# A change to a kernel

A Trainium2 kernel in raw Bass. Each change is traced through the code before it is run; then its result is given, and at the end why.

## The inputs

From the reference program:

~~~python
kernel_name = 'mk_dlrm_tower_d1_rec_r8_270b8a'
~~~

The reference program's inputs, by name, type and shape:

~~~text
dense_ctx: float32 [2048, 16]
ids: int32 [2048, 27]
tbl_0: float32 [12500, 128]
tbl_1: float32 [1250, 128]
tbl_2: float32 [1250, 128]
tbl_3: float32 [125000, 128]
tbl_4: float32 [1250, 128]
tbl_5: float32 [1000, 128]
tbl_6: float32 [12500, 128]
tbl_7: float32 [1250, 128]
tbl_8: float32 [1250, 128]
tbl_9: float32 [12500, 128]
tbl_10: float32 [1250, 128]
tbl_11: float32 [1000, 128]
tbl_12: float32 [12500, 128]
tbl_13: float32 [12500, 128]
tbl_14: float32 [1250, 128]
tbl_15: float32 [1000, 128]
tbl_16: float32 [12500, 128]
tbl_17: float32 [1000, 128]
tbl_18: float32 [1000, 128]
tbl_19: float32 [12500, 128]
tbl_20: float32 [1250, 128]
tbl_21: float32 [12500, 128]
tbl_22: float32 [1250, 128]
tbl_23: float32 [1250, 128]
tbl_24: float32 [1000, 128]
tbl_25: float32 [1000, 128]
tbl_26: float32 [1000, 128]
W_top1: float32 [367, 512]
b_top1: float32 [512]
W_top2: float32 [512, 256]
b_top2: float32 [256]
W_top3: float32 [256, 1]
~~~

## The kernel

This version passes the check below.

~~~python
import numpy as np
SAMPLES, DIM, FEATURES, DENSE = 2048, 128, 27, 16
TILE, TILES_PER_SLAB = 128, 4
SLAB = TILE * TILES_PER_SLAB
SLABS = SAMPLES // SLAB
GROUPS, GROUP = 4, 32
HALF = GROUP // 2
PICKED_ROWS = {5: 1000, 11: 1000, 15: 1000, 17: 1000, 18: 1000, 24: 1000, 25: 1000, 26: 1000}
PICKED = list(PICKED_ROWS)
GATHERED = [f for f in range(FEATURES) if f not in PICKED]
NP, NG = len(PICKED), len(GATHERED)
ORDER = GATHERED + PICKED
CHUNK = 125
CHUNKS = [PICKED_ROWS[f] // CHUNK for f in PICKED]
FIRST = [sum(CHUNKS[:k]) for k in range(NP)]
ALL = sum(CHUNKS)
SHIFTS = (FEATURES - 1) // 2
WRAPPED = FEATURES + SHIFTS
PARTS = 3
ANCHORS = FEATURES // PARTS
PAIRS = ANCHORS * SHIFTS
DENSE_IN = [8, 8, 0]
PART_ROWS = [PAIRS + d for d in DENSE_IN]
H1, H2 = 512, 256
H1C, H2C = H1 // 128, H2 // 128
PER_BANK = 4
BANKFULS = [GATHERED[a:a + PER_BANK] for a in range(0, NG, PER_BANK)]
NB = len(BANKFULS)
RING = 7
RAW = 2
RAW_SIZE = max(CHUNKS) * DIM
LAST_PIECES = [(0, 2), (2, 3), (3, 4)]
MLP = H1C + H2C + 1
TRIPS = [(s, 0, TILES_PER_SLAB) for s in range(SLABS - 1)] + [(SLABS - 1, a, b) for a, b in LAST_PIECES]
WHOLE = SLABS - 1
TURN, PICK, DOTS, LAYER = range(4)
def turn(tile, *banks):
    return [(TURN, tile, j) for j in banks]
def pick_of(*features):
    return [(PICK, 0, k) for k in features]
def dots_of(tile, *halves):
    return [(DOTS, tile, h) for h in halves]
def layer_of(*results, piece=None):
    return [(LAYER, piece, m) for m in results]
BANKS = range(NB)
BEFORE = -1
FIRST_STEPS = (turn(1, 0, 1) + dots_of(0, 0, 1) + turn(1, 2, 3, 4) + pick_of(0) + dots_of(1, 0, 1) + pick_of(1)
               + turn(2, *BANKS) + pick_of(2) + dots_of(2, 0) + pick_of(3) + dots_of(2, 1) + pick_of(4)
               + turn(3, *BANKS) + pick_of(5, 6) + dots_of(3, 0) + pick_of(7) + dots_of(3, 1))
STEPS = (turn(0, 0, 1) + pick_of(0) + turn(0, 2, 3, 4) + pick_of(1) + dots_of(0, 0, 1) + layer_of(0)
         + turn(1, 0, 1) + layer_of(1) + turn(1, 2, 3, 4) + pick_of(2) + dots_of(1, 0) + pick_of(3) + dots_of(1, 1)
         + turn(2, 0, 1) + layer_of(2) + turn(2, 2, 3, 4) + pick_of(4) + dots_of(2, 0) + layer_of(3) + pick_of(5)
         + dots_of(2, 1)
         + turn(3, 0, 1) + layer_of(4) + turn(3, 2, 3, 4) + pick_of(6) + dots_of(3, 0) + pick_of(7) + dots_of(3, 1)
         + layer_of(5, 6))
LAST_STEPS = (turn(0, *BANKS) + dots_of(0, 0, 1) + layer_of(0, 1)
              + turn(1, 0, 1) + layer_of(2) + turn(1, 2, 3, 4) + layer_of(3) + dots_of(1, 0) + layer_of(4)
              + dots_of(1, 1) + layer_of(5, 6)
              + turn(2, *BANKS) + dots_of(2, 0, 1) + layer_of(0, 1, 2, 3, 4, 5, piece=0)
              + turn(3, *BANKS) + layer_of(6, piece=0) + dots_of(3, 0, 1) + layer_of(*range(MLP), piece=1)
              + layer_of(*range(MLP), piece=2))
EARLY = 2
def first_layer_rows():
    rows = []
    dense = FEATURES * (FEATURES - 1) // 2
    for part in range(PARTS):
        for i in range(part * ANCHORS, (part + 1) * ANCHORS):
            for k in range(1, SHIFTS + 1):
                a, b = sorted((ORDER[i], ORDER[(i + k) % FEATURES]))
                rows.append(b * (b - 1) // 2 + a)
        rows += range(dense, dense + DENSE_IN[part])
        dense += DENSE_IN[part]
    return rows
def dense_by_trip(dense):
    tiles = dense.reshape(SLABS, TILES_PER_SLAB, GROUPS, GROUP, DENSE)
    return np.concatenate([tiles[s, a:b].transpose(3, 1, 0, 2).reshape(DENSE, -1) for s, a, b in TRIPS], axis=1)
def constants():
    ident = np.eye(128, dtype=np.float32)
    row_of = np.concatenate([n * np.arange(CHUNK)[:, None] + np.arange(n)[None, :] for n in CHUNKS], axis=1)
    spread = np.repeat(np.eye(NP, dtype=np.float32)[:, :, None], CHUNK, axis=2).reshape(NP, NP * CHUNK)
    return ident, row_of.astype(np.float32), np.ascontiguousarray(spread)
def build(nc, ids, picked_ids, tables, denseT, w1, b1, w2, b2, w3, ident_in, row_of_in, spread_in, out):
    from contextlib import ExitStack
    import concourse.bass as bass
    from concourse import mybir
    from concourse.alu_op_type import AluOpType as ALU
    F32, F16, F32R, I32, U32 = mybir.dt.float32, mybir.dt.float16, mybir.dt.float32r, mybir.dt.int32, mybir.dt.uint32
    ACT = mybir.ActivationFunctionType
    grams = nc.dram_tensor("grams", [FEATURES, WRAPPED, SLAB], F32, kind="Internal").ap()
    last_grams = [nc.dram_tensor(f"last_grams{i}", [FEATURES, WRAPPED, (b - a) * TILE], F32, kind="Internal").ap()
                  for i, (a, b) in enumerate(LAST_PIECES)]
    Q = SLAB // GROUPS
    ctx = ExitStack()
    with ctx:
        def sb(name, shape, dt=F32):
            return ctx.enter_context(nc.sbuf_tensor(name, shape, dt))
        def pb(name):
            return ctx.enter_context(nc.psum_tensor(name, [128, 512], F32))
        def sem(name):
            return ctx.enter_context(nc.semaphore(name))
        ident = sb("ident", [128, 128])
        row_of = sb("row_of", [CHUNK, ALL])
        spread = sb("spread", [NP, NP * CHUNK], F16)
        pids = sb("pids", [NP, SAMPLES], F16)
        index = sb("index", [128, TILES_PER_SLAB, FEATURES], I32)
        rows = sb("rows", [128, 2, NG, DIM])
        hi = sb("hi", [CHUNK, ALL * DIM], F32R)
        lo = sb("lo", [CHUNK, ALL * DIM], F32R)
        onehot = sb("onehot", [CHUNK, RING, SLAB], F32R)
        pickedT = sb("pickedT", [128, 2, NP, SLAB])
        eT = sb("eT", [128, TILE, FEATURES])
        z = sb("z", [128, FEATURES, Q])
        raw = z[:, :, :].rearrange("p j q -> p (j q)")
        zT = sb("zT", [max(PART_ROWS), PARTS, SLAB])
        w1s = sb("w1s", [max(PART_ROWS), PARTS, H1])
        w2s = sb("w2s", [128, H1C, H2])
        w3s = sb("w3s", [128, H2C])
        b1s = sb("b1s", [128, H1C])
        b2s = sb("b2s", [128, H2C])
        h1 = sb("h1", [128, H1C, SLAB])
        h2 = sb("h2", [128, H2C, SLAB])
        ys = sb("ys", [1, SLAB])
        spread_raw = zT[0:NP, :, :].rearrange("p a b -> p (a b)")[:, 0:NP * CHUNK]
        near = h2[0:CHUNK, :, :]
        pids_raw = h1[0:NP, :, :].rearrange("p a b -> p (a b)").bitcast(I32)
        turned = [pb(f"turned{k}") for k in range(2)]
        idb = [pb(f"idb{k}") for k in range(2)]
        pick = pb("pick")
        dots = [pb(f"dots{k}") for k in range(2)]
        layer = pb("layer")
        first_banks = [pick, layer]
        index_loaded = [sem(f"index_loaded{t}") for t in range(TILES_PER_SLAB)]
        gathered = [sem(f"gathered{k}") for k in range(2)]
        ident_loaded = sem("ident_loaded")
        small_loaded = sem("small_loaded")
        weights_loaded = sem("weights_loaded")
        raw_loaded = [sem(f"raw_loaded{k}") for k in range(RAW)]
        hi_split, lo_split = sem("hi_split"), sem("lo_split")
        ids_ready, ids_near, dots_cleared = sem("ids_ready"), sem("ids_near"), sem("dots_cleared")
        turned_filled, turned_copied = sem("turned_filled"), sem("turned_copied")
        vector_turned_copied = sem("vector_turned_copied")
        idb_filled = sem("idb_filled")
        onehot_ready, onehot_used = sem("onehot_ready"), sem("onehot_used")
        pick_copied, picked_placed = sem("pick_copied"), sem("picked_placed")
        dots_filled, dots_copied = sem("dots_filled"), sem("dots_copied")
        grams_stored, zT_loaded = sem("grams_stored"), sem("zT_loaded")
        layer_filled, layer_copied = sem("layer_filled"), sem("layer_copied")
        y_stored, table_in = sem("y_stored"), sem("table_in")
        waited = sem("waited")
        def raw_of(k):
            return raw[0:CHUNK, (k % RAW) * RAW_SIZE:(k % RAW) * RAW_SIZE + CHUNKS[k] * DIM]
        def table_of(k):
            return slice(FIRST[k] * DIM, (FIRST[k] + CHUNKS[k]) * DIM)
        def layer_place(trip, m):
            if not isinstance(trip, int) or trip < WHOLE:
                return layer, slice(0, SLAB)
            _, t0, t1 = TRIPS[trip]
            return [layer, pick, idb[0], idb[1]][(MLP * (trip - WHOLE) + m) % 4], slice(t0 * TILE, t1 * TILE)
        def shared(t, j):
            m = NB * t + j + 1
            return NB * TILES_PER_SLAB * WHOLE + (m + 1) // 2, m // 2
        def used_before(i):
            return i - RING if i >= RING else max(j for j in range(ALL) if j % RING == i) - ALL
        GRAM_STORES, ZT_LOADS = 2 * GROUPS, PARTS + 2
        block = ctx.enter_context(nc.Block())
        @block.gpsimd
        def _(pool):
            def slab(s, first):
                for t in range(TILES_PER_SLAB):
                    n = s * TILES_PER_SLAB + t
                    pool.wait_ge(index_loaded[t], 16 * (s + 1))
                    if not (first and t < 2):
                        pool.wait_ge(turned_filled, NB * (n - 1))
                    pool.sem_inc(waited, 1)
                    for a, f in enumerate(GATHERED):
                        pool.indirect_dma_start(
                            rows[:, t % 2, a, :], None, tables[f],
                            bass.IndirectOffsetOnAxis(ap=index[:, t, f:f + 1].bitcast(U32), axis=0),
                        ).then_inc(gathered[t % 2], 16)
            slab(0, True)
            with pool.Fori(1, SLABS) as s:
                slab(s, False)
        @block.sync
        def _(sp):
            by_tile = ids.rearrange("(n p) f -> p n f", p=TILE)
            tables_by_row = [tables[f].rearrange("(p c) d -> p (c d)", c=c) for f, c in zip(PICKED, CHUNKS)]
            for t in range(TILES_PER_SLAB):
                sp.dma_start(index[:, t, :], by_tile[:, t, :]).then_inc(index_loaded[t], 16)
                if t < RAW:
                    sp.dma_start(raw_of(t), tables_by_row[t]).then_inc(raw_loaded[t], 16)
            for k in range(RAW, NP):
                sp.wait_ge(hi_split, k - RAW + 1)
                sp.wait_ge(lo_split, k - RAW + 1)
                sp.dma_start(raw_of(k), tables_by_row[k]).then_inc(raw_loaded[k % RAW], 16)
            at = 0
            for part, r in enumerate(PART_ROWS):
                sp.dma_start(w1s[0:r, part, :], w1[at:at + r, :]).then_inc(weights_loaded, 16)
                at += r
            sp.dma_start(w2s[:, :, :], w2.rearrange("(c p) n -> p c n", p=128)).then_inc(weights_loaded, 16)
            sp.dma_start(w3s[:, :], w3).then_inc(weights_loaded, 16)
            sp.dma_start(b1s[:, :], b1).then_inc(weights_loaded, 16)
            sp.dma_start(b2s[:, :], b2).then_inc(weights_loaded, 16)
            def next_indices(s):
                for t in range(TILES_PER_SLAB):
                    sp.wait_ge(gathered[t % 2], 16 * NG * (2 * s + t // 2 + 1))
                    sp.sem_inc(waited, 1)
                    sp.dma_start(index[:, t, :], by_tile[:, bass.ds((s + 1) * TILES_PER_SLAB + t, 1), :]
                                 .rearrange("p n f -> p (n f)")).then_inc(index_loaded[t], 16)
            def pairs_to_partitions(trip, first):
                whole = not isinstance(trip, int) or trip < WHOLE
                s, t0, t1 = (trip, 0, TILES_PER_SLAB) if whole else TRIPS[trip]
                sp.wait_ge(dots_copied, 2 * (TILES_PER_SLAB * s + t1))
                sp.sem_inc(waited, 1)
                if not first:
                    sp.wait_ge(zT_loaded, 16 * ZT_LOADS * trip)
                to = grams if whole else last_grams[trip - WHOLE]
                n = (t1 - t0) * TILE
                each = n // GROUPS
                for g in range(GROUPS):
                    for at, width in ((0, FEATURES), (FEATURES, SHIFTS)):
                        sp.dma_start(to[:, at:at + width, g * each:(g + 1) * each],
                                     z[g * 32:g * 32 + FEATURES, 0:width, t0 * GROUP:t1 * GROUP])\
                          .then_inc(grams_stored, 16)
                if not first:
                    sp.wait_ge(layer_filled, MLP * ((trip if whole else WHOLE) - 1) + H1C)
                    sp.sem_inc(waited, 1)
                at = 0
                cols = slice(t0 * TILE, t1 * TILE)
                for part, d in enumerate(DENSE_IN):
                    if d:
                        sp.dma_start(zT[PAIRS:PAIRS + d, part, cols], denseT[at:at + d, bass.ds(s * SLAB + t0 * TILE, n)])\
                          .then_inc(zT_loaded, 16)
                        at += d
                sp.wait_ge(grams_stored, 16 * GRAM_STORES * (trip + 1))
                for part in range(PARTS):
                    i = part * ANCHORS
                    src = bass.AP(to.tensor, (i * WRAPPED + i + 1) * n, [[(WRAPPED + 1) * n, ANCHORS], [n, SHIFTS], [1, n]])
                    sp.dma_start(zT[0:PAIRS, part, cols], src).then_inc(zT_loaded, 16)
            def store_y(trip):
                whole = not isinstance(trip, int) or trip < WHOLE
                s, t0, t1 = (trip, 0, TILES_PER_SLAB) if whole else TRIPS[trip]
                sp.wait_ge(layer_copied, MLP * (trip + 1))
                sp.sem_inc(waited, 1)
                dst = out[bass.ds(s * SLAB + t0 * TILE, (t1 - t0) * TILE), :]
                sp.dma_start(dst.rearrange("(t g q) o -> o g t q", g=GROUPS, q=GROUP),
                             ys[:, t0 * TILE:t1 * TILE].rearrange("o (g t q) -> o g t q", g=GROUPS, q=GROUP))\
                  .then_inc(y_stored, 16)
            next_indices(0)
            pairs_to_partitions(0, True)
            with sp.Fori(1, SLABS - 1) as s:
                next_indices(s)
                pairs_to_partitions(s, False)
                store_y(s - 1)
            pairs_to_partitions(WHOLE, False)
            store_y(WHOLE - 1)
            for trip in range(WHOLE + 1, len(TRIPS)):
                pairs_to_partitions(trip, False)
                store_y(trip - 1)
            store_y(len(TRIPS) - 1)
            sp.wait_ge(y_stored, 16 * len(TRIPS))
        @block.scalar
        def _(act):
            for dst, src in ((row_of[:, :], row_of_in), (spread_raw, spread_in), (pids_raw, picked_ids)):
                act.dma_start(dst, src).then_inc(small_loaded, 16)
            act.dma_start(ident[:, :], ident_in).then_inc(ident_loaded, 16)
            act.wait_ge(dots_cleared, 1)
            nc.scalar.copy(ys[:, 0:1], dots[0][0:1, 0:1]).then_inc(table_in, 1)
            def copy_turned(s, t, j, first):
                n = s * TILES_PER_SLAB + t
                if j < 2 and not (first and t == 0):
                    act.wait_ge(dots_filled, 2 * n)
                act.wait_ge(turned_filled, NB * n + j + 1)
                a, fs = j * PER_BANK, len(BANKFULS[j])
                nc.scalar.copy(eT[:, :, a:a + fs].rearrange("p b f -> p f b"),
                               turned[(NB * t + j) % 2][:, 0:fs * TILE].rearrange("p (f b) -> p f b", f=fs))\
                  .then_inc(turned_copied, 1)
            def place_picked(s, t):
                act.wait_ge(pick_copied, NP * (s + 1))
                nc.scalar.copy(eT[:, :, NG:FEATURES].rearrange("p b f -> p f b"),
                               pickedT[:, bass.ds(s % 2, 1), :, t * TILE:(t + 1) * TILE]
                               .rearrange("p o f b -> p (o f) b")).then_inc(picked_placed, 1)
            def copy_pick(s, k, bank):
                act.wait_ge(onehot_used, ALL * s + FIRST[k] + CHUNKS[k])
                nc.scalar.copy(pickedT[:, bass.ds(s % 2, 1), k, :].rearrange("p o b -> p (o b)"), bank[:, :])\
                  .then_inc(pick_copied, 1)
            def copy_layer(trip, m):
                act.wait_ge(layer_filled, MLP * trip + m + 1)
                bank, cols = layer_place(trip, m)
                src = bank[:, 0:cols.stop - cols.start]
                if m < H1C:
                    op = nc.scalar.activation(h1[:, m, cols], src, ACT.Relu, bias=b1s[:, m:m + 1])
                elif m < H1C + H2C:
                    op = nc.scalar.activation(h2[:, m - H1C, cols], src, ACT.Relu, bias=b2s[:, m - H1C:m - H1C + 1])
                else:
                    if not isinstance(trip, int) or trip > 0:
                        act.wait_ge(y_stored, 16 * (trip if not isinstance(trip, int) or trip < WHOLE else WHOLE))
                    op = nc.scalar.copy(ys[:, cols], src[0:1, :])
                op.then_inc(layer_copied, 1)
            def copy_dots(s, t, h, first):
                if t == 0 and h == 0 and not first:
                    act.wait_ge(grams_stored, 16 * GRAM_STORES * s)
                act.wait_ge(dots_filled, 2 * (s * TILES_PER_SLAB + t) + h + 1)
                q = t % TILES_PER_SLAB * GROUP + h * HALF
                nc.scalar.copy(z[:, :, q:q + HALF].rearrange("p j q -> p q j"),
                               dots[h][:, 0:HALF * FEATURES].rearrange("p (q j) -> p q j", q=HALF))\
                  .then_inc(dots_copied, 1)
            def slab(s, steps, first, last=False):
                for kind, at, x in steps:
                    if kind == TURN and last:
                        if (NB * at + x) % 2 == 0:
                            copy_turned(s, at, x, first)
                    elif kind == TURN:
                        copy_turned(s, at, x, first)
                        if x == 0:
                            place_picked(s, at)
                    elif kind == PICK:
                        copy_pick(s + 1, x, pick)
                    elif kind == DOTS:
                        copy_dots(s, at, x, first)
                    elif at is None:
                        copy_layer(s - 1, x)
                    else:
                        copy_layer(WHOLE + at, x)
            def copy_ids(k):
                act.wait_ge(idb_filled, k + 1)
                if k >= 2:
                    act.wait_ge(onehot_ready, FIRST[k - 1])
                nc.scalar.copy(near[:, k % 2, :], idb[k % 2][0:CHUNK, :]).then_inc(ids_near, 1)
            def split_high(k):
                act.wait_ge(raw_loaded[k % RAW], 16 * (k // RAW + 1))
                nc.scalar.copy(hi[:, table_of(k)], raw_of(k)).then_inc(hi_split, 1)
            split_high(0)
            copy_ids(0)
            split_high(1)
            copy_ids(1)
            for k in range(NP):
                copy_pick(0, k, first_banks[k % 2])
                if k == EARLY:
                    for j in BANKS:
                        copy_turned(0, 0, j, True)
                if k + 2 < NP:
                    copy_ids(k + 2)
                    split_high(k + 2)
            place_picked(0, 0)
            act.wait_ge(weights_loaded, 16 * (PARTS + 4))
            slab(0, FIRST_STEPS, True)
            with act.Fori(1, SLABS - 1) as s:
                slab(s, STEPS, False)
            slab(SLABS - 1, LAST_STEPS, False, last=True)
        @block.vector
        def _(dve):
            for d in dots:
                nc.vector.memset(d[:, :], 0.0).then_inc(dots_cleared, 1)
            dve.wait_ge(small_loaded, 48)
            nc.vector.tensor_copy(spread[:, :], spread_raw).then_inc(ids_ready, 1)
            nc.vector.tensor_copy(pids[:, :], pids_raw).then_inc(ids_ready, 1)
            def one_hots(s, k, first):
                if first:
                    dve.wait_ge(ids_near, k + 1)
                    spread_out = near[:, k % 2, :]
                else:
                    dve.wait_ge(idb_filled, NP * s + k + 1)
                    spread_out = idb[k % 2][0:CHUNK, :]
                for i in range(FIRST[k], FIRST[k] + CHUNKS[k]):
                    if not (first and i < RING):
                        dve.wait_ge(onehot_used, ALL * s + used_before(i) + 1)
                    nc.vector.tensor_scalar(onehot[:, i % RING, :], spread_out, row_of[:, i:i + 1], None,
                                            ALU.is_equal).then_inc(onehot_ready, 1)
            for k in range(NP):
                dve.wait_ge(hi_split, k + 1)
                nc.vector.tensor_tensor(lo[:, table_of(k)], raw_of(k), hi[:, table_of(k)].bitcast(F32),
                                        ALU.subtract).then_inc(lo_split, 1)
                one_hots(0, k, True)
            with dve.Fori(1, SLABS) as s:
                for k in range(NP):
                    one_hots(s, k, False)
            for t in range(TILES_PER_SLAB):
                dve.wait_ge(dots_filled, 2 * (TILES_PER_SLAB * WHOLE + t))
                if t == 0:
                    dve.wait_ge(pick_copied, NP * SLABS)
                nc.vector.tensor_copy(eT[:, :, NG:FEATURES].rearrange("p b f -> p f b"),
                                      pickedT[:, WHOLE % 2, :, t * TILE:(t + 1) * TILE]).then_inc(picked_placed, 1)
                for j in BANKS:
                    if (NB * t + j) % 2 == 1:
                        dve.wait_ge(turned_filled, NB * (TILES_PER_SLAB * WHOLE + t) + j + 1)
                        a, fs = j * PER_BANK, len(BANKFULS[j])
                        nc.vector.tensor_copy(eT[:, :, a:a + fs].rearrange("p b f -> p f b"),
                                              turned[1][:, 0:fs * TILE].rearrange("p (f b) -> p f b", f=fs))\
                          .then_inc(vector_turned_copied, 1)
        @block.tensor
        def _(pe):
            def turn_rows(s, t, j, first, last=False):
                n = s * TILES_PER_SLAB + t
                if j == 0:
                    pe.wait_ge(gathered[t % 2], 16 * NG * (2 * s + t // 2 + 1))
                if last and NB * t + j >= 2:
                    by_scalar, by_vector = shared(t, j - 2)
                    if (NB * t + j) % 2 == 0:
                        pe.wait_ge(turned_copied, by_scalar)
                    else:
                        pe.wait_ge(vector_turned_copied, by_vector)
                elif not (first and t == 0 and j < 2):
                    pe.wait_ge(turned_copied, NB * n + j - 1)
                for c in range(len(BANKFULS[j])):
                    op = nc.tensor.transpose(turned[(NB * t + j) % 2][:, c * TILE:(c + 1) * TILE],
                                             rows[:, t % 2, j * PER_BANK + c, :], ident[:, :])
                op.then_inc(turned_filled, 1)
            def spread_ids(s, k, first):
                if not (first and k < 2):
                    pe.wait_ge(onehot_ready, ALL * s + (FIRST[k - 1] if k >= 2 else 0))
                    pe.sem_inc(waited, 1)
                nc.tensor.matmul(idb[k % 2][0:CHUNK, :], spread[:, k * CHUNK:(k + 1) * CHUNK],
                                 pids[:, bass.ds(s * SLAB, SLAB)], start=True, stop=True).then_inc(idb_filled, 1)
            def pick_feature(s, k, bank, first):
                if k + 1 < NP:
                    spread_ids(s, k + 1, first)
                if not first or k >= 2:
                    pe.wait_ge(pick_copied, k - 1 if first else NP * s + k)
                if first:
                    pe.wait_ge(lo_split, k + 1)
                for c in range(CHUNKS[k]):
                    i = FIRST[k] + c
                    pe.wait_ge(onehot_ready, ALL * s + i + 1)
                    part = slice(i * DIM, (i + 1) * DIM)
                    nc.tensor.matmul(bank[:, :], hi[:, part], onehot[:, i % RING, :], start=c == 0, stop=False)
                    nc.tensor.matmul(bank[:, :], lo[:, part], onehot[:, i % RING, :], start=False,
                                     stop=c == CHUNKS[k] - 1).then_inc(onehot_used, 1)
            def dot_products(s, t, h, first, last=False):
                n = s * TILES_PER_SLAB + t
                if h == 0:
                    if last:
                        by_scalar, by_vector = shared(t, NB - 1)
                        pe.wait_ge(turned_copied, by_scalar)
                        pe.wait_ge(vector_turned_copied, by_vector)
                    else:
                        pe.wait_ge(turned_copied, NB * (n + 1))
                    pe.wait_ge(picked_placed, n + 1)
                if first and t == 0:
                    pe.wait_ge(dots_cleared, h + 1)
                else:
                    pe.wait_ge(dots_copied, 2 * n + h - 1)
                for q in range(HALF):
                    for g in range(GROUPS):
                        b = g * GROUP + h * HALF + q
                        op = nc.tensor.matmul(dots[h][g * 32:g * 32 + FEATURES, q * FEATURES:(q + 1) * FEATURES],
                                              eT[:, b, :], eT[:, b, :], start=True, stop=True, tile_position=(0, 32 * g))
                op.then_inc(dots_filled, 1)
            def dense_layer(trip, m):
                if m == 0:
                    pe.wait_ge(zT_loaded, 16 * ZT_LOADS * (trip + 1))
                bank, cols = layer_place(trip, m)
                if not isinstance(trip, int) or trip < WHOLE:
                    if not (isinstance(trip, int) and trip == 0 and m == 0):
                        pe.wait_ge(layer_copied, MLP * trip + m)
                else:
                    bank_free = max(MLP * trip + m - 3, MLP * WHOLE)
                    layer_read = MLP * trip + (0 if m < H1C else H1C if m < H1C + H2C else H1C + H2C)
                    pe.wait_ge(layer_copied, max(bank_free, layer_read))
                if m < H1C:
                    terms = [(w1s[0:r, p, m * 128:(m + 1) * 128], zT[0:r, p, cols]) for p, r in enumerate(PART_ROWS)]
                elif m < H1C + H2C:
                    a = (m - H1C) * 128
                    terms = [(w2s[:, c, a:a + 128], h1[:, c, cols]) for c in range(H1C)]
                else:
                    terms = [(w3s[:, c:c + 1], h2[:, c, cols]) for c in range(H2C)]
                to = bank[0:128 if m < MLP - 1 else 1, 0:cols.stop - cols.start]
                for i, (w, x) in enumerate(terms):
                    op = nc.tensor.matmul(to, w, x, start=i == 0, stop=i == len(terms) - 1)
                op.then_inc(layer_filled, 1)
            def slab(s, steps, first, last=False):
                if any(kind == PICK for kind, _, _ in steps):
                    spread_ids(s + 1, 0, False)
                for kind, at, x in steps:
                    if kind == TURN:
                        turn_rows(s, at, x, first, last)
                    elif kind == PICK:
                        pick_feature(s + 1, x, pick, False)
                    elif kind == DOTS:
                        dot_products(s, at, x, first, last)
                    elif at is None:
                        dense_layer(s - 1, x)
                    else:
                        dense_layer(WHOLE + at, x)
            pe.wait_ge(ids_ready, 2)
            spread_ids(0, 0, True)
            for k in range(NP):
                pick_feature(0, k, first_banks[k % 2], True)
                if k == EARLY:
                    pe.wait_ge(ident_loaded, 16)
                    for j in BANKS:
                        turn_rows(0, 0, j, True)
            pe.wait_ge(weights_loaded, 16 * (PARTS + 4))
            slab(0, FIRST_STEPS, True)
            with pe.Fori(1, SLABS - 1) as s:
                slab(s, STEPS, False)
            pe.wait_ge(pick_copied, NP * SLABS)
            slab(SLABS - 1, LAST_STEPS, False, last=True)
def kernel(**inputs):
    import concourse.bacc as bacc
    from concourse import mybir
    from concourse.bass_utils import run_bass_kernel_spmd
    nc = bacc.Bacc("TRN2", target_bir_lowering=False, num_devices=1)
    ids = np.ascontiguousarray(inputs["ids"])
    w1 = np.asarray(inputs["W_top1"])
    ident, row_of, spread = constants()
    arrays = {
        "ids": ids,
        "picked_ids": np.ascontiguousarray(ids.T[PICKED]),
        "denseT": dense_by_trip(np.asarray(inputs["dense_ctx"])),
        "w1": np.ascontiguousarray(w1[first_layer_rows()]),
        "b1": np.ascontiguousarray(np.asarray(inputs["b_top1"]).reshape(H1C, 128).T),
        "w2": np.ascontiguousarray(inputs["W_top2"]),
        "b2": np.ascontiguousarray(np.asarray(inputs["b_top2"]).reshape(H2C, 128).T),
        "w3": np.ascontiguousarray(np.asarray(inputs["W_top3"]).reshape(H2C, 128).T),
        "ident_in": ident, "row_of_in": row_of, "spread_in": spread,
    }
    arrays |= {f"tbl_{f}": np.ascontiguousarray(inputs[f"tbl_{f}"]) for f in range(FEATURES)}
    aps = {n: nc.dram_tensor(f"in_{n}", a.shape, mybir.dt.from_np(a.dtype), kind="ExternalInput").ap()
           for n, a in arrays.items()}
    tables = [aps.pop(f"tbl_{f}") for f in range(FEATURES)]
    out = nc.dram_tensor("out_y", [SAMPLES, 1], mybir.dt.float32, kind="ExternalOutput").ap()
    build(nc, tables=tables, out=out, **aps)
    result = run_bass_kernel_spmd(nc, [{f"in_{n}": a for n, a in arrays.items()}], core_ids=[0])
    return result.results[0]["out_y"]
~~~

## The check

Each version is built for the chip and then run in the instruction-level simulator with its race detector on. The run must end, and the outputs must be finite and agree with the reference within bounds. A version can fail by a data race, a semaphore race, a deadlock, NaN or inf, wrong values, a read of memory that it has not written, or a refusal by the build. The simulator fills memory that was never written with NaN and refuses most reads of bytes that still belong to an earlier tile. The race detector takes semaphore waits and drains, with what follows from them, as order. Queue order serves between TensorE's matmuls and transposes, except in the row-tile case below; on another engine it does not order a compute instruction's write after an earlier compute instruction's read, whatever the distance. It also counts as data races, when nothing orders them, two engines on one PSUM bank and 32-partition quadrant, reads included; two matmuls from different row tiles of one tiling mode into one bank and quadrant; and two Pool instructions in which different Q7 cores both read or both write the same 16 partitions, the cores being counted from each operand's start partition. A wait on an engine's compute instruction covers its earlier compute instructions. Most reads of SBUF or PSUM bytes last written under another tensor's name are refused, padding included.

## Change 1, to the kernel above

~~~diff
--- before.py
+++ after.py
@@ -109,7 +109,7 @@
         onehot = sb("onehot", [CHUNK, RING, SLAB], F32R)
         pickedT = sb("pickedT", [128, 2, NP, SLAB])
         eT = sb("eT", [128, TILE, FEATURES])
-        z = sb("z", [128, FEATURES, Q])
+        z = sb("z", [128, WRAPPED, Q])
         raw = z[:, :, :].rearrange("p j q -> p (j q)")
         zT = sb("zT", [max(PART_ROWS), PARTS, SLAB])
         w1s = sb("w1s", [max(PART_ROWS), PARTS, H1])
@@ -142,7 +142,7 @@
         idb_filled = sem("idb_filled")
         onehot_ready, onehot_used = sem("onehot_ready"), sem("onehot_used")
         pick_copied, picked_placed = sem("pick_copied"), sem("picked_placed")
-        dots_filled, dots_copied = sem("dots_filled"), sem("dots_copied")
+        dots_filled, dots_copied, dots_wrapped = sem("dots_filled"), sem("dots_copied"), sem("dots_wrapped")
         grams_stored, zT_loaded = sem("grams_stored"), sem("zT_loaded")
         layer_filled, layer_copied = sem("layer_filled"), sem("layer_copied")
         y_stored, table_in = sem("y_stored"), sem("table_in")
@@ -156,12 +156,16 @@
                 return layer, slice(0, SLAB)
             _, t0, t1 = TRIPS[trip]
             return [layer, pick, idb[0], idb[1]][(MLP * (trip - WHOLE) + m) % 4], slice(t0 * TILE, t1 * TILE)
+        def to_z(bank, t, h, columns, at):
+            q = t * GROUP + h * HALF
+            return (z[:, at:at + columns, q:q + HALF].rearrange("p j q -> p q j"),
+                    bank[:, 0:HALF * FEATURES].rearrange("p (q j) -> p q j", q=HALF)[:, :, 0:columns])
         def shared(t, j):
             m = NB * t + j + 1
             return NB * TILES_PER_SLAB * WHOLE + (m + 1) // 2, m // 2
         def used_before(i):
             return i - RING if i >= RING else max(j for j in range(ALL) if j % RING == i) - ALL
-        GRAM_STORES, ZT_LOADS = 2 * GROUPS, PARTS + 2
+        GRAM_STORES, ZT_LOADS = GROUPS, PARTS + 2
         block = ctx.enter_context(nc.Block())
         @block.gpsimd
         def _(pool):
@@ -210,6 +214,7 @@
                 whole = not isinstance(trip, int) or trip < WHOLE
                 s, t0, t1 = (trip, 0, TILES_PER_SLAB) if whole else TRIPS[trip]
                 sp.wait_ge(dots_copied, 2 * (TILES_PER_SLAB * s + t1))
+                sp.wait_ge(dots_wrapped, 2 * (TILES_PER_SLAB * s + t1))
                 sp.sem_inc(waited, 1)
                 if not first:
                     sp.wait_ge(zT_loaded, 16 * ZT_LOADS * trip)
@@ -217,10 +222,8 @@
                 n = (t1 - t0) * TILE
                 each = n // GROUPS
                 for g in range(GROUPS):
-                    for at, width in ((0, FEATURES), (FEATURES, SHIFTS)):
-                        sp.dma_start(to[:, at:at + width, g * each:(g + 1) * each],
-                                     z[g * 32:g * 32 + FEATURES, 0:width, t0 * GROUP:t1 * GROUP])\
-                          .then_inc(grams_stored, 16)
+                    sp.dma_start(to[:, :, g * each:(g + 1) * each], z[g * 32:g * 32 + FEATURES, :, t0 * GROUP:t1 * GROUP])\
+                      .then_inc(grams_stored, 16)
                 if not first:
                     sp.wait_ge(layer_filled, MLP * ((trip if whole else WHOLE) - 1) + H1C)
                     sp.sem_inc(waited, 1)
@@ -296,14 +299,13 @@
                         act.wait_ge(y_stored, 16 * (trip if not isinstance(trip, int) or trip < WHOLE else WHOLE))
                     op = nc.scalar.copy(ys[:, cols], src[0:1, :])
                 op.then_inc(layer_copied, 1)
-            def copy_dots(s, t, h, first):
+            def copy_dots(s, t, h, first, last):
                 if t == 0 and h == 0 and not first:
                     act.wait_ge(grams_stored, 16 * GRAM_STORES * s)
                 act.wait_ge(dots_filled, 2 * (s * TILES_PER_SLAB + t) + h + 1)
-                q = t % TILES_PER_SLAB * GROUP + h * HALF
-                nc.scalar.copy(z[:, :, q:q + HALF].rearrange("p j q -> p q j"),
-                               dots[h][:, 0:HALF * FEATURES].rearrange("p (q j) -> p q j", q=HALF))\
-                  .then_inc(dots_copied, 1)
+                nc.scalar.copy(*to_z(dots[h], t, h, FEATURES, 0)).then_inc(dots_copied, 1)
+                if not last:
+                    nc.scalar.copy(*to_z(dots[h], t, h, SHIFTS, FEATURES)).then_inc(dots_wrapped, 1)
             def slab(s, steps, first, last=False):
                 for kind, at, x in steps:
                     if kind == TURN and last:
@@ -316,7 +318,7 @@
                     elif kind == PICK:
                         copy_pick(s + 1, x, pick)
                     elif kind == DOTS:
-                        copy_dots(s, at, x, first)
+                        copy_dots(s, at, x, first, last)
                     elif at is None:
                         copy_layer(s - 1, x)
                     else:
@@ -387,6 +389,11 @@
                         nc.vector.tensor_copy(eT[:, :, a:a + fs].rearrange("p b f -> p f b"),
                                               turned[1][:, 0:fs * TILE].rearrange("p (f b) -> p f b", f=fs))\
                           .then_inc(vector_turned_copied, 1)
+                if t == 0:
+                    dve.wait_ge(grams_stored, 16 * GRAM_STORES * WHOLE)
+                for h in range(2):
+                    dve.wait_ge(dots_filled, 2 * (TILES_PER_SLAB * WHOLE + t) + h + 1)
+                    nc.vector.tensor_copy(*to_z(dots[h], t, h, SHIFTS, FEATURES)).then_inc(dots_wrapped, 1)
         @block.tensor
         def _(pe):
             def turn_rows(s, t, j, first, last=False):
@@ -439,6 +446,7 @@
                     pe.wait_ge(dots_cleared, h + 1)
                 else:
                     pe.wait_ge(dots_copied, 2 * n + h - 1)
+                    pe.wait_ge(dots_wrapped, 2 * n + h - 1)
                 for q in range(HALF):
                     for g in range(GROUPS):
                         b = g * GROUP + h * HALF + q
~~~

### Trace

1. The hunks, in order.
- `z` grows from [128, 27, 128] to [128, 40, 128] fp32; the view `raw` follows it.
- New semaphore `dots_wrapped`.
- New helper `to_z`: pairs a slice of `z` with a slice of a `dots` bank.
- `GRAM_STORES` drops from 8 to 4, which touches every wait on `grams_stored`.
- SP waits on `dots_wrapped` in `pairs_to_partitions`.
- One store per group, of all 40 columns of `z`, in place of two.
- `copy_dots` on ScalarE: the main copy increments `dots_copied`; a second copy of 13 columns increments `dots_wrapped`, except in the last slab.
- `slab` passes `last` on to `copy_dots`.
- VectorE, last slab: waits on `grams_stored` and `dots_filled`, reads `dots[h]`, writes `z[:, 27:40, ...]`, increments `dots_wrapped`.
- PE waits on `dots_wrapped` before refilling `dots[h]`.

2. Constants. NG = 19, NB = 5, SHIFTS = 13, WRAPPED = 40, Q = 128, HALF = 16, WHOLE = 3, ALL = 64, PAIRS = 117, and TRIPS has 6 entries.

3. Does SBUF still hold everything? Bytes per partition:
- ident 512, row_of 256, spread 2000, pids 4096, index 432, rows 19456: 26752.
- hi 32768, lo 32768, onehot 14336, pickedT 32768: 112640.
- eT 13824, z 20480, zT 6144, w1s 6144, w2s 4096: 50688.
- w3s 8, b1s 16, b2s 8, h1 8192, h2 4096, ys 2048: 14368.

The total is 204448 bytes. The Trainium skill, "SBUF — State Buffer", gives about 208 KiB usable, which is 212992 bytes, so about 8.5 KB remain. PSUM still has 2 + 2 + 1 + 2 + 1 = 8 banks. The growth fits.

4. `raw` and `to_z`. `raw_of(k)` uses flat columns 0..2047, which are rows j = 0..15 of `z`; widening `z` leaves those offsets as they were. The wrapped columns begin at flat column 27·128 = 3456, clear of `raw`.

`to_z(dots[h], t, h, 27, 0)` reproduces the old copy, since t < 4 makes `t % TILES_PER_SLAB` equal t. `to_z(..., 13, 27)` gives destination and source both of shape [128, 16, 13], with z column 27+j taking dot column j. The removed DMA did the same with `at = FEATURES`, `0:width`. The operands are fp32, PSUM in and SBUF out, legal on ScalarE and on VectorE with one PSUM input.

5. The stores. `to[:, :, g*each:(g+1)*each]` is [27, 40, each], and the source is [27, 40, (t1−t0)·32]. For a whole slab each = 128 = 4·32; for piece (0,2) each = 64; for piece (2,3) each = 32. Four stores a trip give 64, matching `16 * GRAM_STORES * (trip + 1)`: 64 for trip 0, 256 for trip 3, 384 for trip 5. Every column read is written by the two copies first. No wait disappears with the removed inner loop.

6. Counts of `dots_wrapped`. ScalarE gives 8 per slab for slabs 0..2, reaching 24; VectorE adds 8, reaching 32. SP needs 8, 16, 24, then 2·(12+2) = 28, 30, 32; all are reachable.

PE at (n, h) needs 2n+h−1: for n = 1, h = 0 it needs 1, the wrap of (0,0), the earlier reader of `dots[0]`. For n = 12 it needs 23 and 24, from ScalarE. For n = 13, h = 0 it needs 25.

7. Can VectorE's first increment pass for ScalarE's 23rd or 24th? VectorE first waits `grams_stored >= 192`. Those stores are issued after SP's wait `dots_wrapped >= 16, 24` chain, the trip 2 one being 24, which only ScalarE can have supplied by then. All 24 ScalarE increments therefore precede VectorE's first, and the semaphore's meaning is fixed. The same wait orders VectorE's write of `z` after slab 2's stores have read it.

8. Is there a cycle in the last slab? For tile t VectorE places the picked rows, copies its odd banks, then waits for `dots_filled` 25+2t and 26+2t. PE's dots of tile t need VectorE's bank copies of tile t, issued earlier in VectorE's stream, and the wraps of tile t−1.

In `LAST_STEPS`, `dots_of(0,0,1)` precedes `turn(1,...)`. In `turn(1, ...)`, j = 0 (index 5, odd) waits for VectorE's copy of tile 0, j = 3, which is already issued. j = 2 waits for VectorE's copy of tile 1, j = 0, which stands behind the wraps of tile 0. Those need `dots_filled >= 26`, already issued by PE, and `grams_stored >= 192`.

SP's trip 2 stores need `gathered` for slab 2, `dots_copied >= 24`, `dots_wrapped >= 24` and `zT_loaded >= 160`; none of these depends on slab 3. Tiles 2 and 3 follow the same pattern, with dots before the next turn. No deadlock forms.

9. Slabs 0..2, neighbours on ScalarE. The second copy reads the same bank on the same engine and writes disjoint columns of `z`. In slabs 1 and 2 it stands behind the `grams_stored` wait at t = 0, h = 0. PE's new wait `pe.wait_ge(dots_wrapped, 2 * n + h - 1)` keeps the refill behind it. One engine reads the bank, so this part is ordered.

10. The last slab: who reads `dots[h]`, and when? For t = 0, h = 0 ScalarE runs `act.wait_ge(dots_filled, 25)` and then `nc.scalar.copy(*to_z(dots[h], t, h, FEATURES, 0))`. VectorE runs `dve.wait_ge(dots_filled, 2 * (TILES_PER_SLAB * WHOLE + t) + h + 1)`, also 25, and then `nc.vector.tensor_copy(*to_z(dots[h], t, h, SHIFTS, FEATURES))`. Both read bank `dots[0]` over all 128 partitions, so all four quadrants.

Does VectorE wait for ScalarE's copy? It has no wait on `dots_copied`. Its other waits before the copy are `dots_filled >= 24`, `pick_copied >= 32`, `turned_filled` for tile 0 and `grams_stored >= 192`. These imply only `dots_copied >= 24`, the copies of slab 2; the copy in question is number 25.

Does ScalarE wait for VectorE? It never waits on `dots_wrapped`. Its waits lead back to PE's fill of `dots[0]`, which depends on VectorE's placement and bank copies, all issued before the wrap copy.

The two reads are released by one increment and are unordered. The Trainium skill, "PSUM — Partial Sum Buffer", states that ScalarE and VectorE on one bank and quadrant collide even when both only read, and the check counts such a pair as a data race. The same pair recurs for all eight (t, h) of the last slab.

11. Weighing. Space, shapes, semaphore counts and progress close in steps 3 to 9. The fault in step 10 lies in the ordering itself, so it holds on every schedule, and it is reached at tile 12, h = 0. The forecast is a data race: the ScalarE and VectorE reads of `dots[0]` conflict on one PSUM bank.

Verdict before the run: it fails with a data race (chance of passing: 3 in 100).

### Result

The version failed with a data race.

~~~text
PsumBankConflict: PSUM bank conflict (core 0): Activation READ(dots0) and the earlier DVE READ(dots0) both use PSUM bank 5, partitions 0-31, and nothing orders them: the earlier instruction is DVE instruction #272 and engine Activation is only synchronized with DVE instructions through #271.
Prior Instruction I-1807 : DVE TensorCopy wait:S[dots_filled]>=25 out=[dt.float32@z_set+3456:[[5120, 128], [1, 16], [128, 13]]] in=[dt.float32@dots0_set:[[512, 128], [27, 16], [1, 13]]]  update:S[dots_wrapped]++1
Current Instruction I-1265 : ACT TensorCopy wait:S[dots_filled]>=25 out=[dt.float32@z_set:[[5120, 128], [1, 16], [128, 27]]] in=[dt.float32@dots0_set:[[512, 128], [1, 432]]]  update:S[dots_copied]++1
~~~

## Trying a fix

Step 10 found this fault. The message names its first pair: DVE I-1807 and ACT I-1265, both released by `dots_filled` >= 25, read `dots0` in PSUM bank 5; ScalarE is ordered only behind DVE instruction #271, while the wrap copy is #272.

~~~diff
--- before.py
+++ after.py
@@ -393,5 +393,5 @@
                     dve.wait_ge(grams_stored, 16 * GRAM_STORES * WHOLE)
                 for h in range(2):
-                    dve.wait_ge(dots_filled, 2 * (TILES_PER_SLAB * WHOLE + t) + h + 1)
+                    dve.wait_ge(dots_copied, 2 * (TILES_PER_SLAB * WHOLE + t) + h + 1)
                     nc.vector.tensor_copy(*to_z(dots[h], t, h, SHIFTS, FEATURES)).then_inc(dots_wrapped, 1)
         @block.tensor
~~~

VectorE now reads `dots[h]` only after ScalarE's copy 25 + 2t + h, which itself waited for that fill; PE's `dots_wrapped` wait holds the refill behind both. The new risk is a cycle. In `LAST_STEPS` ScalarE's copies of tile t come before its work on later turns, and they need only wraps of older fills. Semaphore counts and space are unchanged, so a pass is likely. Chance of passing: 93 in 100.

The patched version passed the check.

The pass confirms that waiting on `dots_copied` orders all eight pairs of reads and brings no cycle in the last slab; the patched version was not run on a chip. It cures the fault. It gives up only the overlap of the two reads of one bank, and keeps VectorE's wrap copies. A wait on `dots_wrapped` before ScalarE's main copy in the last slab, with VectorE's wait on `dots_filled` kept, is another place to mend, which no run tested; together with this patch it would close a cycle.

## Why change 1 failed

The rule comes from the Trainium skill, "PSUM — Partial Sum Buffer": two engines on one bank and quadrant collide, reads included, and colliding readers mostly get wrong data. Before the change ScalarE was the only reader of `dots[h]`, so its own queue kept these reads apart. A chip would be harmed whenever the two reads overlap (not run).

The trace in hindsight. Step 10 decided it, and the run bears it out. The byte total 204448 and the counts 24 and 32 of `dots_wrapped` recount correctly, and the build accepted the larger `z`, as step 3 expected. The failing run stopped at the first of the eight pairs in step 10. The patched version ran through the last slab to the end, so its changed wait closes no cycle there, and the counts and stores of steps 5 to 7 hold in it.

To carry over. When a change gives a second engine an access, even a read, to a PSUM bank and 32-partition quadrant that another engine already uses, check that waits put one access after the other's completion, directly or through a third engine. A shared wait on the matmul's increment orders each reader after TensorE, not the readers against each other.
